# Reassigning PSUM banks and reordering the engine programs where the second sequence's normalisation and transposes meet the first sequence's decay sums and FFN start

A Trainium2 kernel in raw Bass, reviewed for correctness before it was run.

## The reference

~~~python
import numpy as np
import jax
import jax.numpy as jnp
def _softmax(x, axis=-1):
    return jax.nn.softmax(x, axis=axis)
def _gelu(x):
    return jax.nn.gelu(x, approximate=True)
def _silu(x):
    return jax.nn.silu(x)
def _sigmoid(x):
    return jax.nn.sigmoid(x)
def _layernorm(x, axis=-1, eps=1e-05):
    m = jnp.mean(x, axis=axis, keepdims=True)
    v = jnp.var(x, axis=axis, keepdims=True)
    return (x - m) / jnp.sqrt(v + eps)
def _scatter_add(tgt, idx, src, axis=0):
    return tgt.at[idx].add(src)
def _segment_sum(src, seg, n):
    return jax.ops.segment_sum(src, seg, n)
kernel_name = 'mk_prb_d1_jaxref_r8_228753'
def setup_inputs(seed: int=0):
    np.random.seed(seed)
    _w = jnp.asarray
    def _L0_attn_setup():
        import jax, jax.numpy as jnp
        import numpy as np
        DIM = 256
        H = 32
        N = 128
        G = 1
        K = 4
        HID = 512
        P = HID // H
        CHUNK = 32
        EPS = 1e-06
        DT_MIN, DT_MAX = (0.001, 0.1)
        def _causal_conv_silu(xBC, w, bias):
            b, s, c = xBC.shape
            xp = jnp.pad(xBC, ((0, 0), (K - 1, 0), (0, 0)))
            y = sum((xp[:, k:k + s, :] * w[:, k] for k in range(K))) + bias
            return jax.nn.silu(y)
        def _chunked_scan(x, dt, A, B, C, D):
            b, s, h, p = x.shape
            n = B.shape[-1]
            nc, L = (s // CHUNK, CHUNK)
            xc = x.reshape(b, nc, L, h, p)
            dtc = dt.reshape(b, nc, L, h)
            Bc = B.reshape(b, nc, L, n)
            Cc = C.reshape(b, nc, L, n)
            dA = dtc * A
            dA_cs = jnp.cumsum(dA, axis=2)
            seg = dA_cs[:, :, :, None, :] - dA_cs[:, :, None, :, :]
            mask = jnp.tril(jnp.ones((L, L), bool))[None, None, :, :, None]
            decay = jnp.exp(jnp.where(mask, seg, -jnp.inf))
            CB = jnp.einsum('bcln,bcsn->bcls', Cc, Bc)
            y_intra = jnp.einsum('bcls,bclsh,bcsh,bcshp->bclhp', CB, decay, dtc, xc)
            decay_states = jnp.exp(dA_cs[:, :, -1:, :] - dA_cs)
            states = jnp.einsum('bclh,bclh,bclhp,bcln->bchpn', decay_states, dtc, xc, Bc)
            dA_chunk = dA_cs[:, :, -1, :]
            def step(prev, inp):
                st, dec = inp
                new = prev * jnp.exp(dec)[:, :, None, None] + st
                return (new, prev)
            init = jnp.zeros((b, h, p, n), x.dtype)
            _, prev_states = jax.lax.scan(step, init, (jnp.moveaxis(states, 1, 0), jnp.moveaxis(dA_chunk, 1, 0)))
            prev_states = jnp.moveaxis(prev_states, 0, 1)
            y_inter = jnp.einsum('bcln,bclh,bchpn->bclhp', Cc, jnp.exp(dA_cs), prev_states)
            y = (y_intra + y_inter).reshape(b, s, h, p)
            return y + x * D[None, None, :, None]
        key = jax.random.key(seed)
        ks = jax.random.split(key, 8)
        b, s = (2, 256)
        d_in = 2 * HID + 2 * G * N + H
        conv_dim = HID + 2 * G * N
        return {'x': jax.random.normal(ks[0], (b, s, DIM), jnp.float32), 'W_in': jax.random.normal(ks[1], (d_in, DIM), jnp.float32) / np.sqrt(DIM), 'conv_w': jax.random.normal(ks[2], (conv_dim, K), jnp.float32) / np.sqrt(K), 'conv_b': jnp.zeros((conv_dim,), jnp.float32), 'dt_bias': jnp.zeros((H,), jnp.float32), 'A_log': jnp.log(jax.random.uniform(ks[3], (H,), jnp.float32, 1.0, 16.0)), 'D': jnp.ones((H,), jnp.float32), 'norm_w': jnp.ones((HID,), jnp.float32), 'W_out': jax.random.normal(ks[4], (DIM, HID), jnp.float32) / np.sqrt(HID)}
    _L0_attn_in = _L0_attn_setup()
    def _L0_ffn_setup():
        import jax, jax.numpy as jnp
        import numpy as np
        B, S, H, I = (1, 64, 256, 768)
        def _quantized_matmul(x, w, scale):
            wq = w.astype(jnp.float8_e4m3fn).astype(x.dtype)
            y = jnp.einsum('bsi,io->bso', x, wq)
            return y * scale
        key = jax.random.key(seed)
        ks = jax.random.split(key, 7)
        return {'x': jax.random.normal(ks[0], (B, S, H), dtype=jnp.float32), 'gate_w': jax.random.normal(ks[1], (H, I), dtype=jnp.float32) * 0.02, 'up_w': jax.random.normal(ks[2], (H, I), dtype=jnp.float32) * 0.02, 'down_w': jax.random.normal(ks[3], (I, H), dtype=jnp.float32) * 0.02, 'gate_scale': jax.random.uniform(ks[4], (I,), dtype=jnp.float32, minval=0.5, maxval=1.5), 'up_scale': jax.random.uniform(ks[5], (I,), dtype=jnp.float32, minval=0.5, maxval=1.5), 'down_scale': jax.random.uniform(ks[6], (H,), dtype=jnp.float32, minval=0.5, maxval=1.5)}
    _L0_ffn_in = _L0_ffn_setup()
    _d = {'L0_attn_x': _L0_attn_in['x'], 'L0_attn_W_in': _L0_attn_in['W_in'], 'L0_attn_conv_w': _L0_attn_in['conv_w'], 'L0_attn_conv_b': _L0_attn_in['conv_b'], 'L0_attn_dt_bias': _L0_attn_in['dt_bias'], 'L0_attn_A_log': _L0_attn_in['A_log'], 'L0_attn_D': _L0_attn_in['D'], 'L0_attn_norm_w': _L0_attn_in['norm_w'], 'L0_attn_W_out': _L0_attn_in['W_out'], 'L0_ffn_gate_w': _L0_ffn_in['gate_w'], 'L0_ffn_up_w': _L0_ffn_in['up_w'], 'L0_ffn_down_w': _L0_ffn_in['down_w'], 'L0_ffn_gate_scale': _L0_ffn_in['gate_scale'], 'L0_ffn_up_scale': _L0_ffn_in['up_scale'], 'L0_ffn_down_scale': _L0_ffn_in['down_scale']}
    _x0 = _d['L0_attn_x']
    _d['L0_attn_x'] = jax.random.normal(jax.random.fold_in(jax.random.key(seed), 1), (2, 512, 256), dtype=_x0.dtype)
    del _x0
    return _d
def reference(L0_attn_x, L0_attn_W_in, L0_attn_conv_w, L0_attn_conv_b, L0_attn_dt_bias, L0_attn_A_log, L0_attn_D, L0_attn_norm_w, L0_attn_W_out, L0_ffn_gate_w, L0_ffn_up_w, L0_ffn_down_w, L0_ffn_gate_scale, L0_ffn_up_scale, L0_ffn_down_scale):
    def _L0_attn_ref(x, W_in, conv_w, conv_b, dt_bias, A_log, D, norm_w, W_out):
        import jax, jax.numpy as jnp
        import numpy as np
        DIM = 256
        H = 32
        N = 128
        G = 1
        K = 4
        HID = 512
        P = HID // H
        CHUNK = 32
        EPS = 1e-06
        DT_MIN, DT_MAX = (0.001, 0.1)
        def _causal_conv_silu(xBC, w, bias):
            b, s, c = xBC.shape
            xp = jnp.pad(xBC, ((0, 0), (K - 1, 0), (0, 0)))
            y = sum((xp[:, k:k + s, :] * w[:, k] for k in range(K))) + bias
            return jax.nn.silu(y)
        def _chunked_scan(x, dt, A, B, C, D):
            b, s, h, p = x.shape
            n = B.shape[-1]
            nc, L = (s // CHUNK, CHUNK)
            xc = x.reshape(b, nc, L, h, p)
            dtc = dt.reshape(b, nc, L, h)
            Bc = B.reshape(b, nc, L, n)
            Cc = C.reshape(b, nc, L, n)
            dA = dtc * A
            dA_cs = jnp.cumsum(dA, axis=2)
            seg = dA_cs[:, :, :, None, :] - dA_cs[:, :, None, :, :]
            mask = jnp.tril(jnp.ones((L, L), bool))[None, None, :, :, None]
            decay = jnp.exp(jnp.where(mask, seg, -jnp.inf))
            CB = jnp.einsum('bcln,bcsn->bcls', Cc, Bc)
            y_intra = jnp.einsum('bcls,bclsh,bcsh,bcshp->bclhp', CB, decay, dtc, xc)
            decay_states = jnp.exp(dA_cs[:, :, -1:, :] - dA_cs)
            states = jnp.einsum('bclh,bclh,bclhp,bcln->bchpn', decay_states, dtc, xc, Bc)
            dA_chunk = dA_cs[:, :, -1, :]
            def step(prev, inp):
                st, dec = inp
                new = prev * jnp.exp(dec)[:, :, None, None] + st
                return (new, prev)
            init = jnp.zeros((b, h, p, n), x.dtype)
            _, prev_states = jax.lax.scan(step, init, (jnp.moveaxis(states, 1, 0), jnp.moveaxis(dA_chunk, 1, 0)))
            prev_states = jnp.moveaxis(prev_states, 0, 1)
            y_inter = jnp.einsum('bcln,bclh,bchpn->bclhp', Cc, jnp.exp(dA_cs), prev_states)
            y = (y_intra + y_inter).reshape(b, s, h, p)
            return y + x * D[None, None, :, None]
        b, s, _ = x.shape
        zxbcdt = x @ W_in.T
        z, xBC, dt = jnp.split(zxbcdt, [HID, 2 * HID + 2 * G * N], axis=-1)
        xBC = _causal_conv_silu(xBC, conv_w, conv_b)
        xs, B, C = jnp.split(xBC, [HID, HID + G * N], axis=-1)
        A = -jnp.exp(A_log)
        dt = jnp.clip(jax.nn.softplus(dt + dt_bias), DT_MIN, DT_MAX)
        xs = xs.reshape(b, s, H, P)
        y = _chunked_scan(xs, dt, A, B, C, D).reshape(b, s, HID)
        y = y * jax.nn.silu(z)
        y = y * jax.lax.rsqrt(jnp.mean(y * y, axis=-1, keepdims=True) + EPS) * norm_w
        return y @ W_out.T
    def _L0_ffn_ref(x, gate_w, up_w, down_w, gate_scale, up_scale, down_scale):
        import jax, jax.numpy as jnp
        import numpy as np
        B, S, H, I = (1, 64, 256, 768)
        def _quantized_matmul(x, w, scale):
            wq = w.astype(jnp.float8_e4m3fn).astype(x.dtype)
            y = jnp.einsum('bsi,io->bso', x, wq)
            return y * scale
        gate = jax.nn.silu(_quantized_matmul(x, gate_w, gate_scale))
        up = _quantized_matmul(x, up_w, up_scale)
        fuse = gate * up
        return _quantized_matmul(fuse, down_w, down_scale)
    x = L0_attn_x
    xn = _layernorm(x, axis=-1)
    x = x + _L0_attn_ref(xn, L0_attn_W_in, L0_attn_conv_w, L0_attn_conv_b, L0_attn_dt_bias, L0_attn_A_log, L0_attn_D, L0_attn_norm_w, L0_attn_W_out) + _L0_ffn_ref(xn, L0_ffn_gate_w, L0_ffn_up_w, L0_ffn_down_w, L0_ffn_gate_scale, L0_ffn_up_scale, L0_ffn_down_scale)
    return x
_drawn_inputs = setup_inputs
def setup_inputs(seed=0):
    import zlib
    import numpy as np
    out = dict(_drawn_inputs(seed))
    spreads = {'L0_attn_conv_b': (0.0, 0.8),
     'L0_attn_dt_bias': (0.0, 2.0),
     'L0_attn_D': (1.0, 0.6),
     'L0_attn_norm_w': (1.0, 0.6)}
    factors = {'L0_ffn_gate_scale': 7.642,
     'L0_ffn_up_scale': 8.0,
     'L0_ffn_down_scale': 8.0,
     'L0_attn_A_log': 4.207}
    for name, (base, spread) in spreads.items():
        noise = np.random.default_rng([zlib.crc32(name.encode()), seed]).standard_normal(out[name].shape)
        drawn = base * np.exp(spread * noise) if base else spread * noise
        out[name] = jnp.asarray(drawn.astype(out[name].dtype))
    for name, factor in factors.items():
        out[name] = (out[name] * factor).astype(out[name].dtype)
    return out
~~~

## The kernel before

This version passed the check below.

Parts that the change does not touch are left out, as marked.

~~~python
from contextlib import ExitStack
import concourse.bass as bass
from concourse import mybir
ALU = mybir.AluOpType
ACT = mybir.ActivationFunctionType
F32 = mybir.dt.float32
F32R = mybir.dt.float32r
BF16 = mybir.dt.bfloat16
U32 = mybir.dt.uint32
P = 128
LC = 64
NS = 128
HP = 16
LN_EPS = 1e-5
RMS_EPS = 1e-6
DT_MIN, DT_MAX = 0.001, 0.1
EXPONENT = 0x7F800000
E4M3_MIN_NORMAL = 2.0 ** -6
ROUND_TO_E4M3 = 1.5 * 2.0 ** 20
CONV_ORDER = (4, 5, 0, 1, 2, 3)
FFN0 = range(0, 12)
FFN1 = range(12, 24)
BANKS = [
    [("xn_0", 0), ("w_c0", 0), ("conv_3", 0), ("dtok", 1)] + [("xtok", n) for n in range(8)],
    [("xn_1", 0), ("w_c1", 0), ("z_2", 0), ("xn_1", 1), ("dt", 1)] + [("btcb", n) for n in range(8)],
    [("w_b0", 0), ("dt", 0), ("dtok", 0), ("z_3", 0), ("xn_0", 1)] + [("gu", k) for k in FFN0 if k % 2]
    + [("s", c) for c in range(16) if c % 8 != 7],
    [("w_b1", 0), ("conv_4", 0), ("z_0", 0), ("csT", 0), ("conv_5", 1), ("conv_2", 1), ("z_1", 1)]
    + [("inter", n) for n in range(8)],
    [("w_a0", 0), ("conv_5", 0), ("z_1", 0), ("cs", 0), ("conv_0", 1), ("conv_3", 1), ("z_2", 1), ("cs", 1)]
    + [("y", n) for n in range(8)],
    [("w_a1", 0), ("conv_0", 0), ("conv_4", 1), ("conv_1", 1), ("z_0", 1), ("z_3", 1), ("csT", 1)]
    + [("out", n) for n in range(8)],
    [("wo_0", 0), ("conv_1", 0)] + [("gu", k) for k in FFN0 if k % 2 == 0] + [("gu", k) for k in FFN1],
    [("wo_1", 0), ("conv_2", 0)] + [("down", h) for h in range(4)],
]
def number_jobs():
    found = {}
    for k, users in enumerate(BANKS):
        before, fills = None, 0
        for job in users:
            fills += job[0] not in ("inter", "down")
            found[job] = k, before, fills
            before = job
    return found
def mamba_and_ffn_block(nc, x, w_in, conv_w, conv_b, dt_bias, a_log, d_skip, norm_w, w_out,
                        gate_w, up_w, down_w, gate_scale, up_scale, down_scale, out):
    NB, S, DIM = x.shape
    H = a_log.shape[0]
    HID = norm_w.shape[0]
    CONV = conv_w.shape[0]
    I = gate_w.shape[1]
    TAPS = conv_w.shape[1]
    NT = S // P
    NN = NB * NT
    NC = S // LC
    KT = DIM // P
    NM = HID // P
    NV = CONV // P
    NI = I // P
    NG = H // 2
    GM = NG // NM
    SH = S // 2
    NP = NI * 2 * NB
    Z_STEPS = (4, 5, 7, 9)
    BY_TANH = NP // 2 - 1
    JOB = number_jobs()
    with ExitStack() as ctx:
        def sb(name, shape, dt=F32):
            return ctx.enter_context(nc.sbuf_tensor(name, shape, dt))
        def sem(name):
            return ctx.enter_context(nc.semaphore(name))
        bank = [ctx.enter_context(nc.psum_tensor(f"bank{i}", [P, 512], F32)) for i in range(8)]
        cs_dram = nc.dram_tensor("cs_scratch", [NB, H, S], F32).ap()
# ... lines 75 to 80 left out
        minus_half = sb("minus_half", [P, NT])
        convw = sb("convw", [P, NV, TAPS])
        convb = sb("convb", [P, NV])
        heads = sb("heads", [P, 4])
        dcol = sb("dcol", [P, NM])
        normw = sb("normw", [P, NM])
        gscale = sb("gscale", [P, NI])
        uscale = sb("uscale", [P, NI])
# ... lines 89 to 92 left out
        w_lo = sb("w_lo", [P, KT, 2 * HID + 2 * NS + H], F32R)
        woT = sb("woT", [P, NM, DIM])
        diag_d = sb("diag_d", [P, NM, P])
        gate_q = sb("gate_q", [P, KT, I], F32R)
        up_q = sb("up_q", [P, KT, I], F32R)
# ... lines 98 to 106 left out
        xn_lo = sb("xn_lo", [P, NB, KT, S], F32R)
        xbc = sb("xbc", [P, NB, NV, S])
        sz = sb("sz", [P, NB, NM, S])
        dtA = sb("dtA", [P, S])
        csT = sb("csT", [H, S])
        dtok = sb("dtok", [P, NB, NT, H])
        rest1 = sb("rest1", [P, NT, H])
        da_hi = sb("da_hi", [P, NT, H], BF16)
# ... lines 115 to 127 left out
        inter = sb("inter", [P, 2, HID])
        square = sb("square", [P, NM, P])
        sq2 = sb("sq2", [P, 2, P])
        sqsum = sb("sqsum", [P, P])
# ... lines 132 to 159 left out
        w_hi_ready, w_lo_ready, wo_ready = sem("w_hi_ready"), sem("w_lo_ready"), sem("wo_ready")
        expo_step, magic_ready, added, ffn_q_ready = (
            sem("expo_step"), sem("magic_ready"), sem("added"), sem("ffn_q_ready"))
        xn_hi_ready, xn_lo_ready = sem("xn_hi_ready"), sem("xn_lo_ready")
        dt_exp, dt_ln, dt_clipped, da_ready = sem("dt_exp"), sem("dt_ln"), sem("dt_clipped"), sem("da_ready")
# ... lines 165 to 198 left out
        def read_out(name, n):
            kind, _, i = name.rpartition("_")
            i = int(i) if i.isdigit() else 0
            return {
                "w": lambda: (w_lo_ready, 1 + ("b0", "b1", "a0", "a1", "c0", "c1").index(name[2:])),
                "wo": lambda: (wo_ready, 2 * i + 2),
                "xn": lambda: (xn_lo_ready, n * KT + i + 1),
                "dt": lambda: (dt_exp, n + 1),
                "conv": lambda: (conv_done, n * NV + CONV_ORDER.index(i) + 1),
                "dtok": lambda: (dtok_step, 3 * n + 2),
                "cs": lambda: (cs_s_ready, 4 * n + 4),
                "csT": lambda: (csT_ready, n + 1),
                "z": lambda: (sz_ready, n * NM + i + 1),
                "gu": lambda: (fuse_ready, n + 1),
                "down": lambda: (ffn_out, 2 * n + 2),
                "xtok": lambda: (xdt_ready, n + 1),
                "btcb": lambda: (cbm_ready, 4 * n + 4),
                "s": lambda: (state_ready, states_before(n) + 1),
                "inter": lambda: (inter_ready, n + 1),
# ... lines 218 to 222 left out
        def _(sp):
# ... lines 224 to 241 left out
            with nc.allow_non_contiguous_dma(reason="small parameters"):
                for m in range(NM):
                    sp.dma_start(dcol[:, m:m + 1], bass.AP(tensor=d_skip.tensor, offset=m * (P // HP),
                                                           ap=[[1, P // HP], [0, HP], [1, 1]])).then_inc(d_skip_in, 16)
# ... lines 246 to 250 left out
            def store_cs(b):
                sp.wait_ge(csT_ready, b + 1)
                sp.dma_start(cs_dram[b], csT[:, :]).then_inc(cs_stored, 16)
            def spread_cs(n):
                b, t = divmod(n, NT)
# ... lines 256 to 261 left out
                elif n == 1:
                    wait_filled(sp, "wo_1")
                    sp.wait_ge(ffn_q_ready, 3)
                for j in range(2):
                    src = bass.AP(tensor=cs_dram.tensor, offset=(b * H + j) * S + t * P,
# ... lines 267 to 284 left out
        def _(pool):
# ... lines 286 to 302 left out
            def round_weights(i, nat, q, arrived):
# ... lines 304 to 307 left out
                pool.tensor_tensor(q[:, :, :].rearrange("p k i -> p (k i)"), nat, magic[i % 2],
                                   ALU.subtract).then_inc(ffn_q_ready, 1)
            def segments(n, parts=(0, 1)):
                b, t = divmod(n, NT)
# ... lines 312 to 389 left out
        def _(pe):
# ... lines 391 to 408 left out
            def turn_w_out():
                pe.wait_ge(w_out_in, 16)
                for n in range(2):
# ... lines 412 to 417 left out
                    last.then_inc(fill(f"wo_{n}"), 1)
            def turn_xn(b):
                for k in range(KT):
                    to = claim(f"xn_{k}", b)
# ... lines 422 to 433 left out
            def sums_of_da(b):
                to = claim("csT", b)
                pe.wait_ge(masks_ready, 7)
                pe.wait_ge(da_split, b + 1)
                for t in range(NT):
                    for n, part in enumerate(parts):
                        last = pe.matmul(to[0:H, t * P:(t + 1) * P], part[:, t, :], tri[:, :],
                                         start=(n == 0), stop=(n == 2))
                last.then_inc(fill("csT", b), 1)
                to = claim("cs", b)
                for t in range(NT):
                    for n, part in enumerate(parts):
# ... lines 446 to 450 left out
                for c in range(NC):
                    for n, part in enumerate(parts):
                        last = pe.matmul(to[:, 2 * P + c * H:2 * P + (c + 1) * H], whole[:, c % 2, :],
                                         part[:, c // 2, :], start=(n == 0), stop=(n == 2))
                last.then_inc(fill("cs", b), 1)
            def turn_dt(b):
                to = claim("dtok", b)
                pe.wait_ge(da_ready, b + 1)
                for t in range(NT):
                    last = pe.transpose(to[:, t * 2 * H:(t + 1) * 2 * H], dtA[2 * H:4 * H, t * P:(t + 1) * P],
                                        ident[2 * H:4 * H, 2 * H:4 * H])
                last.then_inc(fill("dtok", b), 1)
            def gate_up(k):
                h, i = divmod(k, NI)
                b, half = divmod(h, 2)
                if k == 0:
                    pe.wait_ge(ffn_q_ready, 2)
                to = claim("gu", k)
                for at, q in ((0, gate_q), (SH, up_q)):
                    for n, (part, kt) in enumerate([(part, kt) for kt in range(KT) for part in (xn_hi, xn_lo)]):
                        last = pe.matmul(to[:, at:at + SH], q[:, kt, i * P:(i + 1) * P],
                                         part[:, b, kt, half * SH:(half + 1) * SH],
                                         start=(n == 0), stop=(n == 2 * KT - 1))
                last.then_inc(fill("gu", k), 1)
            def down(k):
                h, i = divmod(k, NI)
                to = claim("down", h) if i == 0 else bank_of("down", h)
                if k == 0:
                    pe.wait_ge(ffn_q_ready, 3)
                pe.wait_ge(lo_ready, k + 1)
                for t in range(2):
                    for part in (fuse_hi, fuse_lo):
                        last = pe.matmul(to[:, t * DIM:(t + 1) * DIM], part[:, k % 3, t * P:(t + 1) * P],
                                         down_q[:, i, :], start=(i == 0 and t == 0 and part is fuse_hi),
                                         stop=(i == NI - 1 and part is fuse_lo), skip_group_check=True)
                last.then_inc(down_done, 1)
            def turn_tokens(n):
                b, t = divmod(n, NT)
                cols = slice(t * P, (t + 1) * P)
                to = claim("xtok", n)
                for m in range(NM):
                    last = turn(to[:, m * P:(m + 1) * P], xbc[:, b, m, cols], P)
                last.then_inc(fill("xtok", n), 1)
                to = claim("btcb", n)
                turn(to[:, 0:P], xbc[:, b, 4, cols], P)
                pe.matmul(to[:, P:2 * P], xbc[:, b, 4, cols], xbc[:, b, 5, cols],
                          start=True, stop=True).then_inc(fill("btcb", n), 1)
            def chunk_state(c):
                n, e = divmod(c, 2)
# ... lines 500 to 515 left out
            def within_chunks(n):
                b, t = divmod(n, NT)
                to = claim("y", n)
                if n == 0:
                    pe.wait_ge(diag_ready, NM)
                for m in range(NM):
                    pe.matmul(to[:, m * P:(m + 1) * P], diag_d[:, m, :], xbc[:, b, m, t * P:(t + 1) * P],
                              start=(m == 0), stop=False, skip_group_check=True)
                pe.wait_ge(xdiag_ready, 4 * n + 4)
                for m in range(NM):
                    if m % 2 == 0:
                        pe.wait_ge(mix_ready, 2 * n + m // 2 + 1)
# ... lines 528 to 535 left out
                pe.wait_ge(inter_ready, n + 1)
                for m in range(NM):
                    last = pe.matmul(to[:, m * P:(m + 1) * P], inter[:, n % 2, m * P:(m + 1) * P], ident[:, :],
                                     start=False, stop=True, skip_group_check=True)
                last.then_inc(fill("y", n), 1)
            def out_projection(n):
                b, t = divmod(n, NT)
                to = claim("out", n)
                if n == 0:
                    pe.wait_ge(wo_ready, NM)
                pe.wait_ge(y_ready, n + 1)
                for m in range(NM):
                    pe.matmul(to[:, 0:DIM], sz[:, b, m, t * P:(t + 1) * P], woT[:, m, :], start=(m == 0),
                              stop=(m == NM - 1), skip_group_check=True)
            def sum_of_squares(n):
                pe.wait_ge(sqsum_ready, n + 1)
                pe.matmul(bank_of("out", n)[:, DIM:DIM + 1], sqsum[:, :], ones[:, :], start=False, stop=True,
                          skip_group_check=True).then_inc(fill("out", n), 1)
            def convolved(n, b):
                i = CONV_ORDER[n]
                in_projection(f"conv_{i}", b, HID + i * P)
            def dt_projection(b):
                in_projection("dt", b, 2 * HID + 2 * NS + H - P)
            pe.wait_ge(ident_ready, 1)
            turn_w_in("w_b", w_b_in, 32, (8, 9, 10))
            turn_xn(0)
            turn_w_in("w_a", w_a_in, 16, range(4, 8))
            pe.wait_ge(w_lo_ready, 2)
            pe.wait_ge(xn_lo_ready, KT)
            dt_projection(0)
            convolved(0, 0)
            convolved(1, 0)
            turn_w_out()
            pe.wait_ge(w_lo_ready, 4)
            convolved(2, 0)
            turn_dt(0)
            convolved(3, 0)
            turn_w_in("w_c", w_c_in, 16, range(0, 4))
            convolved(4, 0)
            convolved(5, 0)
            pe.wait_ge(w_lo_ready, 6)
            for i in range(NM):
                in_projection(f"z_{i}", 0, i * P)
            sums_of_da(0)
            gate_up(0)
            turn_xn(1)
            pe.wait_ge(xn_lo_ready, 2 * KT)
            dt_projection(1)
            gate_up(1)
            convolved(0, 1)
            convolved(1, 1)
            for j in range(NP // 2):
                if 0 < j < NP // 2 - 1:
                    gate_up(j + 1)
                if j + 2 < NV:
                    convolved(j + 2, 1)
                elif j in Z_STEPS:
                    in_projection(f"z_{Z_STEPS.index(j)}", 1, Z_STEPS.index(j) * P)
                if j:
                    down(j - 1)
                if j == 2:
                    turn_dt(1)
                if j == NV:
                    pe.wait_ge(silu_done, NV)
                    turn_tokens(0)
                if j == NV + 4:
                    sums_of_da(1)
                if j == NV + 5:
                    turn_tokens(1)
            for n in range(NN):
                k = NP // 2 + 2 * n
                chunk_state(2 * n)
                if n and n + 1 < NN:
                    if n + 1 == NT:
                        pe.wait_ge(silu_done, 2 * NV)
                    turn_tokens(n + 1)
                if k < NP:
# ... lines 613 to 630 left out
        def _(act):
# ... lines 632 to 636 left out
                act.dma_start(convw[:, :, :], conv_w.rearrange("(m p) k -> p m k", p=P)).then_inc(front_params_in, 16)
                act.dma_start(convb[:, :], conv_b.rearrange("(m p) -> p m", p=P)).then_inc(front_params_in, 16)
                act.dma_start(normw[:, :], norm_w.rearrange("(m p) -> p m", p=P)).then_inc(norm_w_in, 16)
            def weights_high(name, col, width):
                for k in range(KT):
                    src = wait_filled(act, f"{name}{k}")
                    act.activation(w_hi[:, k, col:col + width], src[:, 0:width], ACT.Copy).then_inc(w_hi_ready, 1)
            def xn_high(b):
                for k in range(KT):
                    src = wait_filled(act, f"xn_{k}", b)
                    act.activation(xn_hi[:, b, k, :], src[:, :], ACT.Copy).then_inc(xn_hi_ready, 1)
            def layer_norm():
                act.wait_ge(shift_ready, 1)
                wait_filled(act, "xn_1", 0)
                for t in range(NT):
                    act.activation(xn[:, t, :], x_sb[:, NT + t, :], ACT.Identity, bias=shift[:, t:t + 1],
                                   scale=rstd[:, t:t + 1]).then_inc(xn_ready, 1)
            def softplus(b, between=lambda: None):
                src = wait_filled(act, "dt", b)
                if b:
                    wait_filled(act, "dtok", b - 1)
                act.activation(dtA[3 * H:4 * H, :], src[3 * H:4 * H, :], ACT.Exp,
                               bias=heads[3 * H:4 * H, 0:1]).then_inc(dt_exp, 1)
                between()
                act.wait_ge(dt_exp, b + 1)
                act.activation(dtA[3 * H:4 * H, :], dtA[3 * H:4 * H, :], ACT.Ln, bias=1.0).then_inc(dt_ln, 1)
            def last_tap(n, b):
                i = CONV_ORDER[n]
                src = wait_filled(act, f"conv_{i}", b)
                if b and n == 0:
                    act.wait_ge(ffn_q_ready, 3)
                act.activation(xbc[:, b, i, :], src[:, :], ACT.Identity, bias=convb[:, i:i + 1],
                               scale=convw[:, i, TAPS - 1:TAPS]).then_inc(tap_done, 1)
            def w_out_normed():
                act.wait_ge(norm_w_in, 16)
                for m in range(NM):
                    src = wait_filled(act, f"wo_{m // 2}")
                    act.activation(woT[:, m, :], src[:, (m % 2) * DIM:(m % 2 + 1) * DIM], ACT.Copy,
                                   scale=normw[:, m:m + 1]).then_inc(wo_ready, 1)
            def diagonals():
                act.wait_ge(d_skip_in, 16 * NM)
                for m in range(NM):
                    act.activation(diag_d[:, m, :], ident[:, :], ACT.Copy, scale=dcol[:, m:m + 1]).then_inc(diag_ready, 1)
            def decays(b):
                src = wait_filled(act, "csT", b)
                if b:
                    act.wait_ge(cs_stored, 16 * b)
                act.activation(csT[:, :], src[0:H, :], ACT.Copy).then_inc(csT_ready, 1)
                src = wait_filled(act, "cs", b)
                act.activation(decay_in[:, b, :, :], src[:, 0:P].rearrange("p (t h) -> p t h", h=H),
                               ACT.Exp).then_inc(decays_ready, 1)
                act.activation(decay_out[:, b, :, :], src[:, P:2 * P].rearrange("p (t h) -> p t h", h=H),
                               ACT.Exp).then_inc(decays_ready, 1)
                act.activation(decay_all[:, b, :, :], src[:, 2 * P:4 * P].rearrange("p (c h) -> p c h", h=H),
                               ACT.Exp).then_inc(decays_ready, 1)
            def silu_conv(n, b):
                i = CONV_ORDER[n]
                act.wait_ge(conv_done, b * NV + n + 1)
                act.activation(xbc[:, b, i, :], xbc[:, b, i, :], ACT.Silu).then_inc(silu_done, 1)
            def silu_z(i, b):
                src = wait_filled(act, f"z_{i}", b)
                act.activation(sz[:, b, i, :], src[:, :], ACT.Silu).then_inc(sz_ready, 1)
            def gate(k):
                i = k % NI
                src = wait_filled(act, "gu", k)
                if k >= 3:
                    act.wait_ge(lo_ready, k - 2)
                if k < BY_TANH:
                    act.activation(fuse[:, k % 3, :], src[:, 0:SH], ACT.Silu,
                                   scale=gscale[:, i:i + 1]).then_inc(gate_ready, 1)
                else:
                    if k == BY_TANH:
                        act.wait_ge(half_scales_ready, 1)
                    act.activation(fuse[:, k % 3, :], src[:, 0:SH], ACT.Tanh,
                                   scale=half_gscale[:, i:i + 1]).then_inc(gate_ready, 1)
            def fuse_high(k):
                act.wait_ge(fuse_ready, k + 1)
                if k >= 3:
                    act.wait_ge(down_done, k - 2)
                act.activation(fuse_hi[:, k % 3, :], fuse[:, k % 3, :], ACT.Copy).then_inc(hi_ready, 1)
            def b_tokens(n):
                src = wait_filled(act, "btcb", n)
                act.wait_ge(zeros_ready, 2)
                if n >= 2:
                    wait_states_made(act, n - 2)
                for e in range(2):
                    rows = slice(e * LC, (e + 1) * LC)
                    act.activation(btok[rows, n % 2, e, :], src[rows, 0:P], ACT.Copy).then_inc(btok_ready, 1)
            def spread_x(n):
                act.wait_ge(xdt_ready, n + 1)
                act.wait_ge(zeros_ready, 2)
                if n >= 2:
# ... lines 729 to 736 left out
                seg = mix[:, n % 3, part * NG // 2:(part + 1) * NG // 2, :]
                act.wait_ge(seg_ready, 2 * n + part + 1)
                act.activation(seg, seg, ACT.Relu).then_inc(seg_capped, 1)
            def exp_segments(n, part):
                seg = mix[:, n % 3, part * NG // 2:(part + 1) * NG // 2, :]
                act.wait_ge(seg_capped, 2 * n + part + 1)
                act.activation(seg, seg, ACT.Exp, scale=-1.0).then_inc(seg_exp, 1)
            def squares(n):
                b, t = divmod(n, NT)
                act.wait_ge(y_ready, n + 1)
                if n:
                    act.wait_ge(sq2_ready, n)
                act.activation(square[:, :, :], sz[:, b, :, t * P:(t + 1) * P], ACT.Square).then_inc(square_ready, 1)
            weights_high("w_b", HID + 512, 2 * P + H)
            xn_high(0)
            act.wait_ge(front_params_in, 4 * 16)
            act.activation(heads[3 * H:4 * H, 2:3], heads[3 * H:4 * H, 1:2], ACT.Exp).then_inc(a_exp, 1)
            weights_high("w_a", HID, 512)
            softplus(0)
            last_tap(0, 0)
            last_tap(1, 0)
            w_out_normed()
            last_tap(2, 0)
            last_tap(3, 0)
            weights_high("w_c", 0, 512)
            last_tap(4, 0)
            last_tap(5, 0)
            diagonals()
            silu_conv(0, 0)
            silu_conv(1, 0)
            for i in range(NM):
                silu_z(i, 0)
            silu_conv(2, 0)
            silu_conv(3, 0)
            act.wait_ge(scales_in, 3 * 16)
            gate(0)
            layer_norm()
            xn_high(1)
            fuse_high(0)
            silu_conv(4, 0)
            silu_conv(5, 0)
            gate(1)
            decays(0)
            softplus(1, between=lambda: last_tap(0, 1))
            last_tap(1, 1)
            for j in range(NP // 2):
                if 0 < j < NP // 2 - 1:
                    gate(j + 1)
                if j + 2 < NV:
                    last_tap(j + 2, 1)
                elif j in Z_STEPS:
                    silu_z(Z_STEPS.index(j), 1)
                if j + 1 < NP // 2:
                    fuse_high(j + 1)
                if NM <= j < NM + NV:
                    silu_conv(j - NM, 1)
                if j == NV + 1:
                    b_tokens(0)
                    spread_x(0)
                    cap_segments(0, 0)
                    cap_segments(0, 1)
            exp_segments(0, 0)
            exp_segments(0, 1)
            for n in range(NN):
                k = NP // 2 + 2 * n
                if k < NP:
                    gate(k)
                if n == 0:
                    decays(1)
                else:
                    squares(n - 1)
                if n + 1 < NN:
                    b_tokens(n + 1)
                if k < NP:
                    fuse_high(k)
                if n + 1 < NN:
                    spread_x(n + 1)
                if k < NP:
                    gate(k + 1)
                    fuse_high(k + 1)
                if n + 1 < NN:
                    for part in range(2):
                        cap_segments(n + 1, part)
                        exp_segments(n + 1, part)
            squares(NN - 1)
        @block.vector
        def _(dve):
            def masks():
# ... lines 825 to 832 left out
                dve.memset(ones[:, :], 1.0).then_inc(masks_ready, 1)
            def layer_norm_stats(b):
                for t in range(NT):
                    if t % 2 == 0:
                        dve.wait_ge(x_in[2 * b + t // 2], 16)
                    if b and t == 0:
                        dve.wait_ge(xn_ready, NT * b)
                    dve.bn_stats(stats[:, t, :], x_sb[:, b * NT + t, :]).then_inc(stats_done, 1)
# ... lines 841 to 844 left out
                dve.tensor_scalar(var_eps[:, :], meanvar[:, :, 1], LN_EPS, None, ALU.add).then_inc(var_ready, 1)
            def layer_norm(b):
                dve.wait_ge(rstd_ready, b + 1)
                if b:
                    wait_filled(dve, "xn_1", b - 1)
                for t in range(NT):
                    dve.tensor_scalar(xn[:, t, :], x_sb[:, b * NT + t, :], meanvar[:, t, 0:1], rstd[:, t:t + 1],
                                      ALU.subtract, ALU.mult).then_inc(xn_ready, 1)
            def minus_mean(b):
                dve.wait_ge(rstd_ready, b + 1)
                dve.scalar_tensor_tensor(out=shift[:, :], in0=meanvar[:, :, 0], scalar=-1.0, in1=rstd[:, :],
# ... lines 856 to 863 left out
            def magic_numbers(i, nat, arrived):
                dve.wait_ge(arrived, 16)
                if i >= 2:
                    dve.wait_ge(ffn_q_ready, i - 1)
                dve.tensor_scalar(magic[i % 2].bitcast(U32), nat.bitcast(U32), EXPONENT, None,
                                  ALU.bitwise_and).then_inc(expo_step, 1)
                dve.wait_ge(expo_step, i + 1)
                dve.tensor_scalar(magic[i % 2], magic[i % 2], E4M3_MIN_NORMAL, ROUND_TO_E4M3, ALU.max,
                                  ALU.mult).then_inc(magic_ready, 1)
            def xn_low(b):
                for k in range(KT):
                    src = wait_filled(dve, f"xn_{k}", b)
# ... lines 876 to 878 left out
            def time_steps(b):
                dve.wait_ge(dt_ln, b + 1)
                dt = dtA[3 * H:4 * H, :]
                dve.tensor_scalar(dt, dt, DT_MIN, DT_MAX, ALU.max, ALU.min).then_inc(dt_clipped, 1)
                dve.wait_ge(dt_clipped, b + 1)
                dve.tensor_scalar(dtA[2 * H:3 * H, :], dt, heads[3 * H:4 * H, 3:4], None,
                                  ALU.mult).then_inc(da_ready, 1)
            def other_taps(*ns, b):
                for k in range(1, TAPS):
                    for at, n in enumerate(ns):
                        i = CONV_ORDER[n]
                        src = bank_of(f"conv_{i}", b)
                        if k == 1:
                            dve.wait_ge(tap_done, b * NV + n + 1)
                        else:
                            dve.wait_ge(tap_step, (b * NV + ns[0]) * (TAPS - 2) + (k - 2) * len(ns) + at + 1)
                        done = tap_step if k < TAPS - 1 else conv_done
                        dve.scalar_tensor_tensor(out=xbc[:, b, i, k:S], in0=src[:, 0:S - k],
                                                 scalar=convw[:, i, TAPS - 1 - k:TAPS - k], in1=xbc[:, b, i, k:S],
                                                 op0=ALU.mult, op1=ALU.add).then_inc(done, 1)
            def split_da(b):
                src = wait_filled(dve, "dtok", b)[:, 0:NT * 2 * H].rearrange("p (t h) -> p t h", h=2 * H)
                if b:
                    wait_filled(dve, "cs", b - 1)
                da = src[:, :, 0:H]
                dve.tensor_copy(dtok[:, b, :, :], src[:, :, H:2 * H]).then_inc(dtok_ready, 1)
                dve.tensor_copy(da_hi[:, :, :], da).then_inc(dtok_step, 1)
                dve.wait_ge(dtok_step, 3 * b + 1)
# ... lines 907 to 911 left out
            def chunk_sums(b):
                src = bank_of("cs", b)
                dve.wait_ge(decays_ready, 3 * (b + 1))
                for j in range(2):
# ... lines 916 to 921 left out
            def x_times_dt(n):
# ... lines 923 to 928 left out
                dve.tensor_tensor(xdt[:, n % 2, :].rearrange("p (h q) -> p h q", q=HP),
                                  src[:, :].rearrange("p (h q) -> p h q", q=HP),
                                  by_head(dtok[:, b, t, :], [P, H, HP]), ALU.mult).then_inc(xdt_ready, 1)
            def masked_cb(n):
                dve.wait_ge(masks_ready, 7)
                dve.wait_ge(btok_ready, 2 * n + 2)
                src = bank_of("btcb", n)
                for e in range(2):
                    rows = slice(e * LC, (e + 1) * LC)
# ... lines 938 to 958 left out
            def scale_inter(n):
# ... lines 960 to 969 left out
                dve.tensor_tensor(inter[rows, n % 2, :].rearrange("p (h q) -> p h q", q=HP),
                                  src[rows, :].rearrange("p (h q) -> p h q", q=HP),
                                  by_head(decay_in[rows, b, t, :], [count, H, HP]), ALU.mult).then_inc(inter_ready, 1)
            def ffn_scales():
                dve.wait_ge(scales_in, 3 * 16)
                dve.tensor_scalar(half_gscale[:, :], gscale[:, :], 0.5, None, ALU.mult).then_inc(half_scales_ready, 1)
                dve.wait_ge(half_scales_ready, 1)
                dve.tensor_tensor(guscale[:, :], half_gscale[:, :], uscale[:, :], ALU.mult).then_inc(scales_ready, 1)
            def fuse_up(k):
                src = bank_of("gu", k)
                scale = uscale
                dve.wait_ge(gate_ready, k + 1)
# ... lines 982 to 997 left out
            def gated(n):
                b, t = divmod(n, NT)
                cols = slice(t * P, (t + 1) * P)
                src = wait_filled(dve, "y", n)
                dve.wait_ge(sz_ready, NM * (b + 1))
                dve.tensor_tensor(sz[:, b, :, cols], src[:, :].rearrange("p (m l) -> p m l", m=NM), sz[:, b, :, cols],
                                  ALU.mult).then_inc(y_ready, 1)
            def ffn_result(h):
# ... lines 1006 to 1012 left out
            def wait_filled_down(h):
                dve.wait_ge(down_done, NI * (h + 1))
                return bank_of("down", h)
            def mean_square(n):
                src = wait_filled(dve, "out", n)
                if n >= 2:
                    dve.wait_ge(rrms_ready, n - 1)
                dve.tensor_scalar(ms[:, n % 2:n % 2 + 1], src[:, DIM:DIM + 1], 1.0 / HID, RMS_EPS, ALU.mult,
                                  ALU.add).then_inc(ms_ready, 1)
            def result(n):
                dve.wait_ge(rrms_ready, n + 1)
                dve.wait_ge(ffn_added, n + 1)
                src = bank_of("out", n)
                dve.scalar_tensor_tensor(out=x_sb[:, n, :], in0=src[:, 0:DIM], scalar=rrms[:, n % 2:n % 2 + 1],
                                         in1=x_sb[:, n, :], op0=ALU.mult, op1=ALU.add).then_inc(res_ready, 1)
            layer_norm_stats(0)
            layer_norm(0)
            masks()
            weights_low("w_b", 0, HID + 512, 2 * P + H)
            xn_low(0)
            dve.wait_ge(a_exp, 1)
            dve.tensor_scalar(heads[3 * H:4 * H, 3:4], heads[3 * H:4 * H, 2:3], -1.0, None,
                              ALU.mult).then_inc(a_neg, 1)
            magic_numbers(0, gate_nat, gate_in)
            weights_low("w_a", 2, HID, 512)
            dve.wait_ge(a_neg, 1)
            time_steps(0)
            magic_numbers(1, up_nat, up_in)
            other_taps(0, 1, b=0)
            weights_low("w_c", 4, 0, 512)
            split_da(0)
            magic_numbers(2, down_nat, down_in)
            layer_norm_stats(1)
            other_taps(2, 3, b=0)
            minus_mean(1)
            other_taps(4, 5, b=0)
            fuse_up(0)
            xn_low(1)
            ffn_scales()
            fuse_up(1)
            chunk_sums(0)
            other_taps(0, b=1)
            time_steps(1)
            other_taps(1, b=1)
            for j in range(NP // 2):
                if j == NI:
                    ffn_result(0)
                if j + 2 < NP // 2:
                    fuse_up(j + 2)
                if j + 2 < NV:
                    other_taps(j + 2, b=1)
                if j == 2:
                    split_da(1)
                if j == NV:
                    x_times_dt(0)
                    masked_cb(0)
            for n in range(NN):
                k = NP // 2 + 2 * n
                if n:
                    gated(n - 1)
                    mix_tile(n, 0)
                next_state(2 * n)
                if n == 0:
                    mix_tile(0, 0)
                    mix_tile(0, 1)
                if k < NP:
                    fuse_up(k)
                if n == 0:
                    ffn_result(1)
# ... lines 1082 to 1105 left out
_INS = ['L0_attn_x', 'L0_attn_W_in', 'L0_attn_conv_w', 'L0_attn_conv_b', 'L0_attn_dt_bias', 'L0_attn_A_log',
        'L0_attn_D', 'L0_attn_norm_w', 'L0_attn_W_out', 'L0_ffn_gate_w', 'L0_ffn_up_w', 'L0_ffn_down_w',
        'L0_ffn_gate_scale', 'L0_ffn_up_scale', 'L0_ffn_down_scale']
def kernel(**inputs):
# ... lines 1110 to 1115 left out
    for name in _INS:
        a = _np.ascontiguousarray(inputs[name])
        arrays[f"in_{name}"] = a
        args.append(nc.dram_tensor(f"in_{name}", a.shape, _mybir.dt.from_np(a.dtype), kind="ExternalInput").ap())
    shape = inputs['L0_attn_x'].shape
    args.append(nc.dram_tensor("out_0", shape, _mybir.dt.float32, kind="ExternalOutput").ap())
# ... lines 1122 to 1125 left out
~~~

## The change

The change brings the second batch's layer norm, its transposes and its high/low split forward, so that they no longer wait behind the first gate/up job. To do so it moves `xn_0`/`xn_1` of batch 1 into the banks freed by `z_0`/`z_1`, moves `csT`/`cs` of batch 0 into the banks freed by `z_2`/`z_3`, and gives `gu` 1 a place behind the new `xn_0`. The PE, ACT and DVE programs are reordered to match. The wait for the third quantised FFN weight moves from the first tap of batch 1 to its first z gate, so that the taps start earlier.

~~~diff
--- before.py
+++ after.py
@@ -21,14 +21,14 @@
 FFN0 = range(0, 12)
 FFN1 = range(12, 24)
 BANKS = [
     [("xn_0", 0), ("w_c0", 0), ("conv_3", 0), ("dtok", 1)] + [("xtok", n) for n in range(8)],
-    [("xn_1", 0), ("w_c1", 0), ("z_2", 0), ("xn_1", 1), ("dt", 1)] + [("btcb", n) for n in range(8)],
-    [("w_b0", 0), ("dt", 0), ("dtok", 0), ("z_3", 0), ("xn_0", 1)] + [("gu", k) for k in FFN0 if k % 2]
+    [("xn_1", 0), ("w_c1", 0), ("z_2", 0), ("csT", 0), ("dt", 1)] + [("btcb", n) for n in range(8)],
+    [("w_b0", 0), ("dt", 0), ("dtok", 0), ("z_3", 0), ("cs", 0)] + [("gu", k) for k in FFN0 if k % 2 and k > 1]
     + [("s", c) for c in range(16) if c % 8 != 7],
-    [("w_b1", 0), ("conv_4", 0), ("z_0", 0), ("csT", 0), ("conv_5", 1), ("conv_2", 1), ("z_1", 1)]
+    [("w_b1", 0), ("conv_4", 0), ("z_0", 0), ("xn_0", 1), ("gu", 1), ("conv_5", 1), ("conv_2", 1), ("z_1", 1)]
     + [("inter", n) for n in range(8)],
-    [("w_a0", 0), ("conv_5", 0), ("z_1", 0), ("cs", 0), ("conv_0", 1), ("conv_3", 1), ("z_2", 1), ("cs", 1)]
+    [("w_a0", 0), ("conv_5", 0), ("z_1", 0), ("xn_1", 1), ("conv_0", 1), ("conv_3", 1), ("z_2", 1), ("cs", 1)]
     + [("y", n) for n in range(8)],
     [("w_a1", 0), ("conv_0", 0), ("conv_4", 1), ("conv_1", 1), ("z_0", 1), ("z_3", 1), ("csT", 1)]
     + [("out", n) for n in range(8)],
     [("wo_0", 0), ("conv_1", 0)] + [("gu", k) for k in FFN0 if k % 2 == 0] + [("gu", k) for k in FFN1],
@@ -575,11 +575,11 @@
             convolved(5, 0)
             pe.wait_ge(w_lo_ready, 6)
             for i in range(NM):
                 in_projection(f"z_{i}", 0, i * P)
+            turn_xn(1)
             sums_of_da(0)
             gate_up(0)
-            turn_xn(1)
             pe.wait_ge(xn_lo_ready, 2 * KT)
             dt_projection(1)
             gate_up(1)
             convolved(0, 1)
@@ -663,9 +663,9 @@
             def last_tap(n, b):
                 i = CONV_ORDER[n]
                 src = wait_filled(act, f"conv_{i}", b)
                 if b and n == 0:
-                    act.wait_ge(ffn_q_ready, 3)
+                    act.wait_ge(ffn_q_ready, 2)
                 act.activation(xbc[:, b, i, :], src[:, :], ACT.Identity, bias=convb[:, i:i + 1],
                                scale=convw[:, i, TAPS - 1:TAPS]).then_inc(tap_done, 1)
             def w_out_normed():
                 act.wait_ge(norm_w_in, 16)
@@ -694,8 +694,10 @@
                 act.wait_ge(conv_done, b * NV + n + 1)
                 act.activation(xbc[:, b, i, :], xbc[:, b, i, :], ACT.Silu).then_inc(silu_done, 1)
             def silu_z(i, b):
                 src = wait_filled(act, f"z_{i}", b)
+                if b and i == 0:
+                    act.wait_ge(ffn_q_ready, 3)
                 act.activation(sz[:, b, i, :], src[:, :], ACT.Silu).then_inc(sz_ready, 1)
             def gate(k):
                 i = k % NI
                 src = wait_filled(act, "gu", k)
@@ -763,22 +765,22 @@
             last_tap(5, 0)
             diagonals()
             silu_conv(0, 0)
             silu_conv(1, 0)
-            for i in range(NM):
-                silu_z(i, 0)
+            silu_z(0, 0)
+            silu_z(1, 0)
+            layer_norm()
+            xn_high(1)
+            silu_z(2, 0)
+            silu_z(3, 0)
             silu_conv(2, 0)
             silu_conv(3, 0)
             act.wait_ge(scales_in, 3 * 16)
             gate(0)
-            layer_norm()
-            xn_high(1)
-            fuse_high(0)
-            silu_conv(4, 0)
-            silu_conv(5, 0)
             gate(1)
             decays(0)
             softplus(1, between=lambda: last_tap(0, 1))
+            fuse_high(0)
             last_tap(1, 1)
             for j in range(NP // 2):
                 if 0 < j < NP // 2 - 1:
                     gate(j + 1)
@@ -787,8 +789,10 @@
                 elif j in Z_STEPS:
                     silu_z(Z_STEPS.index(j), 1)
                 if j + 1 < NP // 2:
                     fuse_high(j + 1)
+                if j < NV - NM:
+                    silu_conv(NM + j, 0)
                 if NM <= j < NM + NV:
                     silu_conv(j - NM, 1)
                 if j == NV + 1:
                     b_tokens(0)
@@ -1039,17 +1043,17 @@
             time_steps(0)
             magic_numbers(1, up_nat, up_in)
             other_taps(0, 1, b=0)
             weights_low("w_c", 4, 0, 512)
+            layer_norm_stats(1)
             split_da(0)
             magic_numbers(2, down_nat, down_in)
-            layer_norm_stats(1)
+            minus_mean(1)
             other_taps(2, 3, b=0)
-            minus_mean(1)
+            xn_low(1)
             other_taps(4, 5, b=0)
+            ffn_scales()
             fuse_up(0)
-            xn_low(1)
-            ffn_scales()
             fuse_up(1)
             chunk_sums(0)
             other_taps(0, b=1)
             time_steps(1)
~~~

## The check

The check is the build for the chip, then a run in the instruction-level simulator with its race detector on. The run must end, and the outputs must be finite and agree with the reference within bounds. The ways it can end:

A. it passes
B. a data race: two accesses to the same memory (SBUF, PSUM or DRAM) that nothing orders, a PSUM bank conflict among them
C. a semaphore race: a wait that different increments can meet, or an increment or clear that is not ordered with a wait and can change what the wait sees
D. deadlock or hang: instructions wait on each other for ever, whether the build finds the cycle, the simulator stops, or the run times out
E. NaN or inf turns up in an output or on the way
F. wrong values: finite, but they differ from the reference by more than the check allows
G. a read of memory that was never written or still holds another tile's data, or an access out of bounds
H. the build refuses the kernel: no space, an operand or instruction that the hardware rules do not allow, or a check of the builder such as low-precision accumulation
I. the chip stops the program with an error

## The review, before the run

**Bank order against PE order.** Each `claim` relies on the predecessor in `BANKS`, so the PE program must fill each bank in list order.
- Bank 1: `z_2`, `csT` 0, `dt` 1. PE issues the z loop, `sums_of_da(0)`, `dt_projection(1)`. The order matches.
- Bank 2: `z_3`, `cs` 0, `gu` 3. It matches.
- Bank 3: `z_0`, `xn_0` 1, `gu` 1, `conv_5` 1. It matches.
- Bank 4: `z_1`, `xn_1` 1, `conv_0` 1. It matches.
- `("gu", k) ... k > 1` removes `gu` 1 from bank 2, so no job is listed twice.

**New cross-engine waits, in PE order.**
- `turn_xn(1)` claims banks 3 and 4 on `sz_ready` 1 and 2. ACT now runs `silu_z(0, 0)` and `silu_z(1, 0)` before `layer_norm()`, so these are met.
- Its data comes from ACT `layer_norm()`, which waits for `shift_ready` 1 from `minus_mean(1)`. DVE runs `layer_norm_stats(1)` earlier, and nothing before `minus_mean(1)` needs the new transposes.
- `sums_of_da(0)` claims on `sz_ready` 3 and 4. ACT gives these after `xn_high(1)`, whose fills PE has already issued. Safe.
- `gate_up(0)` waits for `conv_done` 4 and `ffn_q_ready` 2. DVE's `other_taps(2, 3, b=0)` and Pool supply them. Safe.
- `pe.wait_ge(xn_lo_ready, 2 * KT)` is met by `xn_low(1)`, which needs only `xn_high(1)` and the fills. Safe.
- `dt_projection(1)` now follows `csT` 0 in bank 1, so its claim is `"csT": lambda: (csT_ready, n + 1)`, a wait for `csT_ready` ≥ 1. Before the change the predecessor was `xn_1` 1, and the wait was `xn_lo_ready` 4.

**The place that deserves the least trust: `dt_projection(1)`.** The only increment of `csT_ready` is in `decays`: `act.activation(csT[:, :], src[0:H, :], ACT.Copy).then_inc(csT_ready, 1)`. ACT's order is `gate(0)`, `gate(1)`, `decays(0)`.

`gate(1)` starts with `wait_filled(act, "gu", k)`. `gu` 1 is the fifth fill of bank 3, after `w_b1`, `conv_4`, `z_0` and `xn_0` 1, so ACT waits for that bank's count to reach 5. The fifth fill is PE's `gate_up(1)`, and PE's order is `dt_projection(1)`, then `gate_up(1)`.

- PE stands at `dt_projection(1)` and needs `csT_ready` 1 (now 0).
- ACT stands at `gate(1)` and needs bank 3's fill 5 (now 4).

Each queue is in order, and no other engine increments either semaphore. DVE has passed `fuse_up(0)` and stops in `fuse_up(1)` on `gate_ready` 2. SP stops in `store_cs(0)` on `csT_ready` 1. Nothing can break the cycle.

The old assignment did not have this edge, because `dt` 1 depended only on DVE's `xn_low(1)`. Running `decays(0)` before `gate(1)`, or issuing `gate_up(1)` before `dt_projection(1)`, would open it. If `claim` did not wait, `dt` 1 would instead overwrite `csT` 0 before ACT copies it, but the bank scheme clearly waits.

**Relaxed weight wait.** `last_tap(0, 1)` now waits for `ffn_q_ready` 2, and `silu_z(0, 1)` waits for 3. This suits gate and up weights staged in `xbc[:, 1]` (2 × 1536 = 3072 columns, an exact fit) and down weights staged in `sz[:, 1]`. The views are not shown, so an early overwrite cannot be excluded. ACT does not reach `last_tap(0, 1)`, since it lies behind `gate(1)`.

**Other reuse before the stop.**
- `xn` is rewritten only after `wait_filled(act, "xn_1", 0)`. Safe.
- `layer_norm_stats(1)` still waits for `xn_ready` 4, and the new place only moves it earlier on the same engine. Safe.
- `conv_done`, `sz_ready` and `silu_done` keep their increment order. Moving `silu_conv(4, 0)` and `silu_conv(5, 0)` into the loop still precedes PE's wait for 6 at `j == NV`.
- Numerics, shapes and dtypes are unchanged, and no operand is new.

Chances: A 3%, B 3%, C 1%, D 90%, E 0.5%, F 1%, G 1%, H 0.5%, I 0%.

Forecast: D

## The result

The version deadlocked.

~~~text
DeadlockException: Deadlock detected!
simulate(): machine quiescent with 61 timeline(s) still parked — deadlock:
  core 0 I-164: parked on SemWait { wait: SyncWait { sync_type: semaphore, id: 185, ant_name: Some("hi_ready"), wait_mode: sem_ge_imm, wait_value: Some(1), wait_reg: None }, receive_overhead_ns: 35 }
  core 0 I-166: parked on DeviceAcquire { device: Engine { engine: Pool, component: WAIT_STAGE }, role: OTHER, parts: DeviceParts { mask: 65535, mode: 0 } }
  core 0 I-168: parked on DeviceAcquire { device: Engine { engine: Pool, component: WAIT_STAGE }, role: OTHER, parts: DeviceParts { mask: 65535, mode: 0 } }
  core 0 I-170: parked on DeviceAcquire { device: Engine { engine: Pool, component: WAIT_STAGE }, role: OTHER, parts: DeviceParts { mask: 65535, mode: 0 } }
  core 0 I-1738: parked on SemWait { wait: SyncWait { sync_type: semaphore, id: 103, ant_name: Some("bank3_full"), wait_mode: sem_ge_imm, wait_value: Some(5), wait_reg: None }, receive_overhead_ns: 8 }
  core 0 I-1740: parked on DeviceAcquire { device: Engine { engine: Activation, component: WAIT_STAGE }, role: OTHER, parts: DeviceParts { mask: 65535, mode: 0 } }
  core 0 I-1742: parked on DeviceAcquire { device: Engine { engine: Activation, component: WAIT_STAGE }, role: OTHER, parts: DeviceParts { mask: 65535, mode: 0 } }
  core 0 I-1743: parked on DeviceAcquire { device: Engine { engine: Activation, component: WAIT_STAGE }, role: OTHER, parts: DeviceParts { mask: 65535, mode: 0 } }
  core 0 I-1744: parked on DeviceAcquire { device: Engine { engine: Activation, component: WAIT_STAGE }, role: OTHER, parts: DeviceParts { mask: 65535, mode: 0 } }
  core 0 I-1746: parked on DeviceAcquire { device: Engine { engine: Activation, component: WAIT_STAGE }, role: OTHER, parts: DeviceParts { mask: 65535, mode: 0 } }
  core 0 I-2261: parked on SemWait { wait: SyncWait { sync_type: semaphore, id: 183, ant_name: Some("gate_ready"), wait_mode: sem_ge_imm, wait_value: Some(2), wait_reg: None }, receive_overhead_ns: 7 }
  core 0 I-2263: parked on DeviceAcquire { device: Engine { engine: DVE, component: WAIT_STAGE }, role: OTHER, parts: DeviceParts { mask: 65535, mode: 0 } }
  core 0 I-2264: parked on DeviceAcquire { device: Engine { engine: DVE, component: WAIT_STAGE }, role: OTHER, parts: DeviceParts { mask: 65535, mode: 0 } }
  core 0 I-2265: parked on DeviceAcquire { device: Engine { engine: DVE, component: WAIT_STAGE }, role: OTHER, parts: DeviceParts { mask: 65535, mode: 0 } }
[cut]
~~~

## The repair

A later version passed the same check. Against the failing version:

~~~diff
--- before.py
+++ after.py
@@ -574,20 +574,20 @@
             convolved(4, 0)
             convolved(5, 0)
             pe.wait_ge(w_lo_ready, 6)
             for i in range(NM):
                 in_projection(f"z_{i}", 0, i * P)
             turn_xn(1)
             sums_of_da(0)
             gate_up(0)
             pe.wait_ge(xn_lo_ready, 2 * KT)
+            gate_up(1)
             dt_projection(1)
-            gate_up(1)
             convolved(0, 1)
             convolved(1, 1)
             for j in range(NP // 2):
                 if 0 < j < NP // 2 - 1:
                     gate_up(j + 1)
                 if j + 2 < NV:
                     convolved(j + 2, 1)
                 elif j in Z_STEPS:
                     in_projection(f"z_{Z_STEPS.index(j)}", 1, Z_STEPS.index(j) * P)
@@ -671,23 +671,24 @@
                 act.wait_ge(norm_w_in, 16)
                 for m in range(NM):
                     src = wait_filled(act, f"wo_{m // 2}")
                     act.activation(woT[:, m, :], src[:, (m % 2) * DIM:(m % 2 + 1) * DIM], ACT.Copy,
                                    scale=normw[:, m:m + 1]).then_inc(wo_ready, 1)
             def diagonals():
                 act.wait_ge(d_skip_in, 16 * NM)
                 for m in range(NM):
                     act.activation(diag_d[:, m, :], ident[:, :], ACT.Copy, scale=dcol[:, m:m + 1]).then_inc(diag_ready, 1)
-            def decays(b):
+            def cs_by_head(b):
                 src = wait_filled(act, "csT", b)
                 if b:
                     act.wait_ge(cs_stored, 16 * b)
                 act.activation(csT[:, :], src[0:H, :], ACT.Copy).then_inc(csT_ready, 1)
+            def decays(b):
                 src = wait_filled(act, "cs", b)
                 act.activation(decay_in[:, b, :, :], src[:, 0:P].rearrange("p (t h) -> p t h", h=H),
                                ACT.Exp).then_inc(decays_ready, 1)
                 act.activation(decay_out[:, b, :, :], src[:, P:2 * P].rearrange("p (t h) -> p t h", h=H),
                                ACT.Exp).then_inc(decays_ready, 1)
                 act.activation(decay_all[:, b, :, :], src[:, 2 * P:4 * P].rearrange("p (c h) -> p c h", h=H),
                                ACT.Exp).then_inc(decays_ready, 1)
             def silu_conv(n, b):
                 i = CONV_ORDER[n]
@@ -768,18 +769,19 @@
             silu_conv(1, 0)
             silu_z(0, 0)
             silu_z(1, 0)
             layer_norm()
             xn_high(1)
             silu_z(2, 0)
             silu_z(3, 0)
             silu_conv(2, 0)
             silu_conv(3, 0)
+            cs_by_head(0)
             act.wait_ge(scales_in, 3 * 16)
             gate(0)
             gate(1)
             decays(0)
             softplus(1, between=lambda: last_tap(0, 1))
             fuse_high(0)
             last_tap(1, 1)
             for j in range(NP // 2):
                 if 0 < j < NP // 2 - 1:
@@ -800,18 +802,19 @@
                     cap_segments(0, 0)
                     cap_segments(0, 1)
             exp_segments(0, 0)
             exp_segments(0, 1)
             for n in range(NN):
                 k = NP // 2 + 2 * n
                 if k < NP:
                     gate(k)
                 if n == 0:
+                    cs_by_head(1)
                     decays(1)
                 else:
                     squares(n - 1)
                 if n + 1 < NN:
                     b_tokens(n + 1)
                 if k < NP:
                     fuse_high(k)
                 if n + 1 < NN:
                     spread_x(n + 1)
~~~

## Which parts matter

Each of these was run through the same check:

- only the part of the repair at lines 583 to 584 (from `dt_projection(1)`) of the failing version: passed the check
- only the part of the repair at lines 685 to 685 (from `src = wait_filled(act, "cs", b)`) of the failing version: deadlocked, as before

## Why

**The lines.** The new bank list puts `csT` of batch 0 directly before `dt` of batch 1: `("z_2", 0), ("csT", 0), ("dt", 1)`. By the table in `read_out`, `"csT": lambda: (csT_ready, n + 1)`, PE may claim that bank for `dt` 1 only when `csT_ready` has reached 1. In the passing version the job before `dt` 1 was `xn_1` 1. There the wait was `xn_lo_ready` 4, which DVE raises in `xn_low(1)`; by the code shown, that does not depend on `gate(1)`.

**The order in each program.** PE issues `sums_of_da(0)`, `gate_up(0)`, the wait for `xn_lo_ready`, `dt_projection(1)` and then `gate_up(1)`. ACT issues `gate(0)`, `gate(1)` and then `decays(0)`.

The only increment of `csT_ready` is the `ACT.Copy` at the head of `decays`, so it stands after `gate(1)` on ACT. `gate(1)` waits for `gu` 1 to be filled. That job now has a place in bank 3 after `w_b1`, `conv_4`, `z_0` and `xn_0` of batch 1, so it is the fifth fill. The fifth fill is issued by `gate_up(1)`, which stands after `dt_projection(1)` on PE.

**Who waits for whom.** PE stops in `dt_projection(1)` until ACT reaches `decays(0)`. ACT stops in `gate(1)` until PE reaches `gate_up(1)`. Neither can move.

**The message.**
- The wait on `bank3_full` for 5 is ACT in `gate(1)`.
- The wait on `gate_ready` for 2 is DVE in `fuse_up(1)`, which needs `gate(1)`.
- The wait on `hi_ready` for 1 depends on `fuse_high(0)`. That call stands behind `softplus(1, ...)` on ACT and therefore also behind `gate(1)`.
- The entries parked on `WAIT_STAGE` for Pool, Activation and DVE are further instructions of those engines; the three waits above account for why those engines stand still.

PE's own entry falls in the part that is cut, and the body of `claim` is left out. PE's wait on `csT_ready` is therefore read from `BANKS` and `read_out`, not from the tool.

**The repair.** Issuing `gate_up(1)` before `dt_projection(1)` passed the check alone, so it is sufficient. `gate_up(1)` claims bank 3 on `xn_lo_ready` 3, and the line before it already waits for 4. It then gives the fifth fill, ACT passes `gate(1)` and runs `decays(0)`, and `csT_ready` reaches 1 for `dt_projection(1)`. This is a real cure: the claim still protects `csT` 0 until ACT has copied it.

The rest of the repair splits `decays` and calls `cs_by_head(0)` before `gate(0)`. By the code this would also cut the cycle, because `csT_ready` would then rise before `gate(1)`; that change without the swap is not run.

The single-part run at line 685 does not test it. The repair inserts a second `def decays(b):` there. Without the rename of the first definition, the second replaces it, the copy that raises `csT_ready` disappears, and the kernel still deadlocks. `cs_by_head(1)` only keeps batch 1's copy in its former place.

**Not settled.** The moved wait for `ffn_q_ready` 3 and the earlier `layer_norm()` remain in the version that passed, so they are not faults by themselves, and neither stands in the cycle. Whether the call to `cs_by_head(0)` brings anything beyond the swap is not shown.

## On a chip

The same cycle would hang a chip: both waits are semaphore waits in the kernel (PE's as read from the bank scheme), and each increment stands behind the other wait in its engine's program order. The Trainium skill's "Debugging Trainium Hangs" names an unsatisfiable set of semaphore waits as a cause of kernel hangs, with the run ending in a timeout; no chip run is shown.

## The review in hindsight

The review was right in both the letter and the cause. The deciding step was to take the new predecessor of `dt` 1 from `BANKS`, look up its release in `read_out` ("a wait for `csT_ready` ≥ 1"), and then place that increment in ACT's order behind `gate(1)`. It also counted `gu` 1 as the fifth fill of bank 3, which is the value in the message, and it placed DVE at `gate_ready` 2.

Of its two suggested openings, "issuing `gate_up(1)` before `dt_projection(1)`" is the part that passed alone. Running `decays(0)` before `gate(1)` is not run in that form.

One stopped engine was not listed. The message shows a wait on `hi_ready` for 1 beside parked Pool instructions. That `fuse_high(0)`, which raises it, had moved behind `softplus(1, ...)` on ACT could be seen in the diff, but the wait itself is in lines left out. This does not affect the cycle.

## What to carry to other kernels

When a job gets a new predecessor in a shared bank or buffer, look up what releases that predecessor, find the increment that meets the wait, and write down what stands before it in its engine's program. Then check whether any of those instructions waits, directly or through another engine, for something the claiming engine issues only after the claim. A program order left untouched can become a deadlock when only the bank table changes: here `dt_projection(1)` before `gate_up(1)` and `gate(1)` before `decays(0)` were both in the passing version.
